# A change to a kernel

A Trainium2 kernel in raw Bass. Each change is traced through the code before it is run; then its result is given, and at the end why.

## The inputs

The reference program's inputs, by name, type and shape:

~~~text
x: float32 [4, 256, 256]
ctx_2048: float32 [4, 1601, 256]
pos_BxS2: int32 [4, 1601]
itok_BxS_4096_4607: int32 [4, 256]
mask_BxS2_bk0: bool [4, 1601]
L0_attn_qn_g: float32 [256]
L0_attn_qn_b: float32 [256]
L0_attn_kvn_g: float32 [256]
L0_attn_kvn_b: float32 [256]
L0_attn_Wq: float32 [256, 256]
L0_attn_bq: float32 [256]
L0_attn_Wkv: float32 [256, 512]
L0_attn_bkv: float32 [512]
L0_attn_Wo: float32 [256, 256]
L0_attn_bo: float32 [256]
L0_attn_ln_g: float32 [16]
L0_attn_ln_b: float32 [16]
L0_ffn_w_fc: float32 [1024, 256]
L0_ffn_w_proj: float32 [256, 1024]
L1_attn_norm_scale: float32 [256]
L1_attn_conv_w: float32 [256, 1, 4]
L1_attn_conv_b: float32 [256]
L1_attn_in_proj_w: float32 [768, 256]
L1_attn_dt_bias: float32 [256]
L1_attn_head_mix: float32 [16, 16]
L1_attn_out_proj_w: float32 [256, 256]
L1_xattn_Wq: float32 [2048, 256]
L1_xattn_Wk: float32 [512, 256]
L1_xattn_Wv: float32 [512, 256]
L1_xattn_Wo: float32 [256, 2048]
L1_xattn_q_norm_w: float32 [128]
L1_xattn_k_norm_w: float32 [128]
L1_ffn_w_gate: float32 [256, 8]
L1_ffn_wi_0: float32 [8, 256, 128]
L1_ffn_wi_1: float32 [8, 256, 128]
L1_ffn_wo: float32 [8, 128, 256]
~~~

## The kernel

This version passes the check below. Parts that the changes do not touch are left out, as marked.

~~~python
import math
from contextlib import ExitStack
import numpy as np
import concourse.bass as bass
from concourse import mybir
ALU = mybir.AluOpType
ACT = mybir.ActivationFunctionType
F32 = mybir.dt.float32
BF16 = mybir.dt.bfloat16
F16 = mybir.dt.float16
I32 = mybir.dt.int32
U32 = mybir.dt.uint32
U8 = mybir.dt.uint8
AX_X = mybir.AxisListType.X
P = 128
BATCH, SEQ, DM = 4, 256, 256
QT = SEQ // P
TILES = BATCH * QT
TOK = BATCH * SEQ
DC = DM // P
# ... lines 21 to 40 left out
    def sem(self, name):
        s = self.ctx.enter_context(self.nc.semaphore(f"{self.name}_{name}"))
        self.numbers.append(s.num)
        return s
# ... lines 45 to 71 left out
def self_attention(nc, x, const, w):
    with Stage(nc, "self") as st:
        sb, sem = st.sb, st.sem
        ps = st.banks()
# ... lines 76 to 101 left out
        turn = sb("turn", [P, TILES, 2, HD0 // 2])
# ... lines 103 to 114 left out
        inv = sb("inv", [P, P])
# ... lines 116 to 121 left out
        xn_ready, xt_ready, qin_ready, kvin_ready = sem("xn_ready"), sem("xt_ready"), sem("qin_ready"), sem("kvin_ready")
# ... lines 123 to 129 left out
        with nc.Block() as block:
# ... lines 131 to 182 left out
            def _(ve):
# ... lines 184 to 194 left out
                link(nc.vector.reciprocal(size[:, 0, :], size[:, 0, :]))
# ... lines 196 to 198 left out
                link(nc.vector.reciprocal(rs[:, 2, :], rs[:, 1, :]))
                for t in range(TILES):
                    nc.vector.tensor_scalar(xn[:, t, :], x[:, t, :], mean_var[:, t, 0:1], rs[:, 2, t:t + 1],
                                            ALU.subtract, ALU.mult).then_inc(xn_ready, 1)
                nc.vector.tensor_copy(ident_b[:], ident[:]).then_inc(ident_ready, 1)
                ve.wait_ge(loaded, 16 * 14)
                for b in range(BATCH):
                    ve.wait_ge(xt_ready, b + 1)
# ... lines 207 to 210 left out
                def waves_of(t):
# ... lines 212 to 215 left out
                    nc.vector.tensor_tensor(by_cos[:], qk_v, turn[:, t, 0, :].unsqueeze(1).unsqueeze(3).to_broadcast(wide), ALU.mult)
                    nc.vector.tensor_tensor(by_sin[:], qk_v, turn[:, t, 1, :].unsqueeze(1).unsqueeze(3).to_broadcast(wide),
# ... lines 218 to 232 left out
                def invert(t):
# ... lines 234 to 236 left out
                    nc.vector.reciprocal(hinv[:, t % 2, :], hstat[:, t % 2, 3, :]).then_inc(hinv_ready, 1)
# ... lines 238 to 244 left out
                def mask(u):
# ... lines 246 to 248 left out
                    for t in range(QT):
                        span = slice(t * P, t * P + (t + 1) * P)
# ... lines 251 to 254 left out
                def normalise(u):
                    b, g = divmod(u, GROUPS)
                    ve.wait_ge(pv_done, u + 1)
                    link(nc.vector.reciprocal(inv[:], ps[:, 3, P:2 * P]))
                    nc.vector.tensor_tensor(att[:, g, b * P:(b + 1) * P], ps[:, 3, 0:P], inv[:], ALU.mult).then_inc(att_ready, 1)
# ... lines 260 to 275 left out
            def _(ac):
# ... lines 277 to 282 left out
                for b in range(BATCH):
                    for t in range(QT * b, QT * (b + 1)):
                        last = nc.scalar.activation(turn[:, t], wave[:, :, t % QT, :], ACT.Identity, scale=size[:, 2, t:t + 1])
# ... lines 286 to 298 left out
                def copy_turned(t):
                    ac.wait_ge(padded_t, t + 1)
                    bank = ps[:, 2 * (t % 2):2 * (t % 2) + 2, :].rearrange("p a (g n) -> p a g n", g=4)
                    nc.scalar.copy(q_t[:, :, t * P:(t + 1) * P], bank[:, 0])
                    nc.scalar.copy(k_t[:, :, t * P:(t + 1) * P], bank[:, 1]).then_inc(qkt_ready, 1)
                def take_values(t):
                    ac.wait_ge(qkv_ready, t + 1)
                    nc.scalar.copy(v[:, HD0 + t * HEADS * PAD:HD0 + (t + 1) * HEADS * PAD].rearrange("p (h d) -> p h d", h=HEADS)[:, :, 0:HD0], ps[:, 6 + t % 2, 0:DM].rearrange("p (h d) -> p h d", h=HEADS)).then_inc(v_taken, 1)
# ... lines 307 to 314 left out
                def exponent(u):
                    ac.wait_ge(lowered, QT * (u + 1))
                    flat = sm[:, u % 3].rearrange("p i n -> p (i n)")
                    nc.scalar.activation(flat, flat, ACT.Exp, scale=float(HD0) ** -0.5).then_inc(probs_ready, 1)
                def copy_pt(u):
# ... lines 320 to 322 left out
                    nc.scalar.copy(p_t[:, u % 2, :], ps[:, 0:3, :].rearrange("p a n -> p (a n)")).then_inc(pt_ready, 1)
# ... lines 324 to 329 left out
            def _(pe):
                for b in range(BATCH):
                    pe.wait_ge(xn_ready, 2 * b + 2)
# ... lines 333 to 336 left out
                    last.then_inc(xt_ready, 1)
                def project(t):
# ... lines 339 to 343 left out
                    tok = slice(t * P, (t + 1) * P)
                    for dst, src, wt, bias in ((ps[:, 4 + t % 2, 0:DM], qin_t, w_qk[:, :, 0:DM], b_qk[0:1, 0:DM]),
                                               (ps[:, 4 + t % 2, DM:2 * DM], kvin_t, w_qk[:, :, DM:2 * DM], b_qk[0:1, DM:2 * DM]),
                                               (ps[:, 6 + t % 2, 0:DM], kvin_t, w_v, b_v[0:1, :])):
                        for c in range(DC):
                            nc.tensor.matmul(dst, src[:, c, tok], wt[:, c, :], start=(c == 0), stop=False)
# ... lines 350 to 371 left out
                def score(u):
# ... lines 373 to 375 left out
                    for t in range(QT):
                        for i in range(4):
                            rows = slice(PAD * i, PAD * (i + 1))
# ... lines 379 to 381 left out
                def turn_probs(u):
# ... lines 383 to 385 left out
                    for i in range(4):
                        for t in range(QT):
                            for c in range(t + 1):
                                to = i * SEQ + t * P if c == 0 else 4 * SEQ + i * P
                                last = nc.tensor.transpose(ps[:, to // 512, to % 512:to % 512 + P],
# ... lines 391 to 442 left out
def memory_attention(nc, x, const, a, w, kept):
    with Stage(nc, "memory") as st:
        sb, sem = st.sb, st.sem
        ps = st.banks()
# ... lines 447 to 458 left out
        xn_t = [sb(f"xn_t_{part}", [P, DC, TOK], BF16) for part in ("hi", "lo")]
# ... lines 460 to 472 left out
        xn_ready, xt_ready, xnt_hi, xnt_lo = sem("xn_ready"), sem("xt_ready"), sem("xnt_hi"), sem("xnt_lo")
        scores_ready, masked_ready, shift_ready, probs_ready = sem("scores_ready"), sem("masked_ready"), sem("shift_ready"), sem("probs_ready")
        turned, pt_hi, pt_lo, pv_done, added = sem("turned"), sem("pt_hi"), sem("pt_lo"), sem("pv_done"), sem("added")
# ... lines 476 to 496 left out
        def turned_probs(t, g):
            n = TURNS * t + g
            if g < TURNS - 1:
                return ps[:, 4 + n % 2, :].rearrange("p (c n) -> p c n", c=4), slice(0, P), slice(0, 4)
            return ps[0:CTX_REST, 4 + n % 2, 0:P].unsqueeze(1), slice(0, CTX_REST), slice(0, 1)
        with nc.Block() as block:
            @block.sync
            def _(sp):
# ... lines 505 to 516 left out
                def piece(i):
                    if i >= 1:
                        sp.wait_ge(piece_lo, i)
                    to = kept["raw"][:].rearrange("p (c n) -> p c n", c=DC) if i < 2 else kept["raw"][:]
                    sp.dma_start(to, piece_src(i)).then_inc(piece_loaded, 16)
# ... lines 522 to 568 left out
            def _(ve):
# ... lines 570 to 573 left out
                for t in range(TILES):
                    nc.vector.tensor_scalar(xn[:, t, :], x[:, t, :], mean_var[:, t, 0:1], rs[:, 1, t:t + 1],
                                            ALU.subtract, ALU.mult).then_inc(xn_ready, 1)
                for b in range(BATCH):
                    ve.wait_ge(xnt_hi, b + 1)
                    tok = slice(b * SEQ, (b + 1) * SEQ)
                    nc.vector.tensor_tensor(xn_t[1][:, :, tok], ps[:, 4 + b, :].rearrange("p (c n) -> p c n", c=DC), xn_t[0][:, :, tok],
                                            ALU.subtract).then_inc(xnt_lo, 1)
# ... lines 582 to 598 left out
                def add_read(t):
                    ve.wait_ge(probs_ready, t + 1)
                    nc.vector.tensor_scalar(seen[:, t:t + 1], mx[:, t:t + 1], MASKED / 2, None, ALU.is_gt)
                    link(nc.vector.reciprocal(gain[:, t:t + 1], sums[:, t:t + 1]))
# ... lines 603 to 635 left out
            def _(ac):
                def turned_high(b):
# ... lines 638 to 640 left out
                    nc.scalar.copy(ctx_t[0][:, b % 2], raw_t[:, b % 2]).then_inc(turned_hi, 1)
                def plain_high(b):
# ... lines 643 to 645 left out
                    nc.scalar.copy(ctx[0][:, b % 2], raw[:, b % 2]).then_inc(plain_hi, 1)
                def exponent(t):
                    ac.wait_ge(shift_ready, t + 1)
                    if t >= 2:
                        ac.wait_ge(turned, TURNS * (t - 1))
                    nc.scalar.activation(probs[:, t % 2, :], masked[:], ACT.Exp, bias=shift[:, t:t + 1], scale=SCALE,
                                         accum_out=sums[:, t:t + 1]).then_inc(probs_ready, 1)
                def high(t, g):
                    n = TURNS * t + g
                    part, rows, some = turned_probs(t, g)
                    ac.wait_ge(turned, n + 1)
                    if n >= 2:
                        ac.wait_ge(pv_done, n - 1)
                    nc.scalar.copy(p_t[0][rows, n % 2, some, :], part).then_inc(pt_hi, 1)
                def piece_high(i):
                    ac.wait_ge(piece_loaded, 16 * (i + 1))
                    nc.scalar.copy(piece_part(i, 0), piece_raw(i)).then_inc(piece_hi, 1)
                turned_high(0)
                for b in range(BATCH):
                    ac.wait_ge(xt_ready, b + 1)
                    nc.scalar.copy(xn_t[0][:, :, b * SEQ:(b + 1) * SEQ], ps[:, 4 + b, :].rearrange("p (c n) -> p c n", c=DC)).then_inc(xnt_hi, 1)
# ... lines 667 to 681 left out
            def _(pe):
                for b in range(BATCH):
                    pe.wait_ge(xn_ready, 2 * b + 2)
# ... lines 685 to 688 left out
                    last.then_inc(xt_ready, 1)
                pe.wait_ge(xnt_lo, BATCH)
                def score(t):
# ... lines 692 to 696 left out
                    for i, (s, n) in enumerate(CHUNKS):
                        for one, two in TERMS:
                            for c in range(DC):
                                last = nc.tensor.matmul(ps[:, i, 0:n], xn_t[one][:, c, t * P:(t + 1) * P], ctx_t[two][:, b % 2, c, s:s + n],
                                                        start=(one == two and c == 0), stop=(one == 1 and c == DC - 1))
                    last.then_inc(scores_ready, 1)
                def turn(t, g):
# ... lines 704 to 711 left out
                    last.then_inc(turned, 1)
# ... lines 713 to 727 left out
                for t in range(TILES):
                    pe.wait_ge(probs_ready, t + 1)
                    turn(t, 0)
                    turn(t, 1)
# ... lines 732 to 734 left out
                    turn(t, 2)
                    read(t, 1)
                    turn(t, 3)
                    read(t, 2)
                    read(t, 3)
def ternary_ffn(nc, x, const, a):
    with Stage(nc, "ffn") as st:
        sb, sem = st.sb, st.sem
        ps = st.banks()
# ... lines 744 to 782 left out
        with nc.Block() as block:
# ... lines 784 to 806 left out
            def _(ve):
# ... lines 808 to 811 left out
                for s in range(2):
                    tiles = range(HALF_TILES * s, HALF_TILES * (s + 1))
                    some = slice(tiles.start, tiles.stop)
# ... lines 815 to 819 left out
                    link(nc.vector.reciprocal(top[:, 1, some], top[:, 0, some]))
# ... lines 821 to 828 left out
                nc.vector.reciprocal(per_size[:], per_size[:]).then_inc(sizes_known, 1)
# ... lines 830 to 832 left out
                def ternary(i):
                    flat = tern[i][:].rearrange("p c n -> p (c n)")
                    nc.vector.tensor_scalar(below[:, i], raw[i][:], per_size[:, i:i + 1], -0.5, ALU.mult, ALU.is_lt)
                    link(nc.vector.tensor_scalar(flat, raw[i][:], per_size[:, i:i + 1], 0.5, ALU.mult, ALU.is_gt))
                    return nc.vector.tensor_tensor(flat, flat, below[:, i], ALU.subtract)
                ternary(0).then_inc(fc_ready, 1)
                ve.wait_ge(fc_ready, 1)
                for b in range(BATCH):
                    ve.wait_ge(hi_ready, b + 1)
                    tok = slice(b * SEQ, (b + 1) * SEQ)
                    nc.vector.tensor_tensor(rows_lo[:, :, tok], ps[:, 4 + b, :].rearrange("p (c n) -> p c n", c=DC),
                                            rows_hi[:, :, tok], ALU.subtract).then_inc(lo_ready, 1)
                ternary(1).then_inc(proj_ready, 1)
                def quantise(t):
# ... lines 847 to 849 left out
                    link(nc.vector.reciprocal(htop[:, 1, t:t + 1], htop[:, 0, t:t + 1]))
# ... lines 851 to 879 left out
            def _(ac):
# ... lines 881 to 884 left out
                for b in range(BATCH):
                    ac.wait_ge(rows_t, b + 1)
                    nc.scalar.copy(rows_hi[:, :, b * SEQ:(b + 1) * SEQ],
# ... lines 888 to 905 left out
                def high(t):
# ... lines 907 to 909 left out
                    nc.scalar.copy(h_hi[:, t % 2], ps[:, 4:6, :].rearrange("p a (c n) -> p (a c) n", n=P)).then_inc(hhi_ready, 1)
# ... lines 911 to 922 left out
            def _(pe):
# ... lines 924 to 934 left out
                def up(t):
                    if t >= 2:
                        pe.wait_ge(h_ready, t - 1)
                    tok = slice(t * P, (t + 1) * P)
                    for n in range(2):
                        for k, (part, c) in enumerate((part, c) for part in (rows_hi, rows_lo) for c in range(DC)):
                            last = nc.tensor.matmul(ps[:, 2 * (t % 2) + n, :], part[:, c, tok], tern[0][:, c, n * 512:(n + 1) * 512],
                                                    start=(k == 0), stop=(k == 3))
                    last.then_inc(up_ready, 1)
                def turn(t):
# ... lines 945 to 967 left out
                for t in range(TILES):
                    turn(t)
# ... lines 970 to 976 left out
def gated_scan(nc, x, const, a, w, kept, first_row):
    with Stage(nc, "scan") as st:
        sb, sem = st.sb, st.sem
        ps = st.banks()
# ... lines 981 to 1018 left out
        xr_ready, xt_ready, scaled, conv_done, xs_ready = sem("xr_ready"), sem("xt_ready"), sem("scaled"), sem("conv_done"), sem("xs_ready")
# ... lines 1020 to 1024 left out
        xn_ready, normed_added = sem("xn_ready"), sem("normed_added")
# ... lines 1026 to 1028 left out
        def pair(j):
            return ps[:, 2 * (j % 4):2 * (j % 4) + 2, :].rearrange("p a n -> p (a n)")
        def projected(c, name):
            return pair(PROJECTED.index((c, name)))
# ... lines 1033 to 1038 left out
        with nc.Block() as block:
# ... lines 1040 to 1051 left out
            def _(gp):
# ... lines 1053 to 1075 left out
                gp.wait_ge(xn_ready, TILES)
# ... lines 1077 to 1087 left out
            def _(ve):
# ... lines 1089 to 1098 left out
                for h in range(2):
                    rows = slice(PAIR_ROWS * h, PAIR_ROWS * (h + 1))
# ... lines 1101 to 1114 left out
                for t in range(TILES):
                    nc.vector.tensor_scalar(xn[:, t, :], x[:, t, :], mean_var[:, t, 0:1], rs[:, 3, t:t + 1],
                                            ALU.subtract, ALU.mult).then_inc(xn_ready, 1)
# ... lines 1118 to 1178 left out
                for c in range(DC):
                    ve.wait_ge(mixed, c + 1)
                    ve.wait_ge(gate_ready, c + 1)
                    nc.vector.tensor_tensor(y[:, c, :], pair(c), gate[:, c, :], ALU.mult).then_inc(y_ready, 1)
# ... lines 1183 to 1187 left out
            def _(ac):
# ... lines 1189 to 1192 left out
                for b in range(BATCH):
                    ac.wait_ge(xt_ready, b + 1)
# ... lines 1195 to 1198 left out
                for h in range(2):
                    for c in range(DC):
                        rows = slice(PAIR_ROWS * h, PAIR_ROWS * (h + 1))
# ... lines 1202 to 1205 left out
                nc.scalar.copy(in_t[0][:, :, 0:CTX], ctx_t[:]).then_inc(ctx_hi, 1)
# ... lines 1207 to 1228 left out
            def _(pe):
                for b in range(BATCH):
# ... lines 1231 to 1235 left out
                    last.then_inc(xt_ready, 1)
# ... lines 1237 to 1279 left out
QH, KVH, HD = 16, 4, 128
REP = QH // KVH
KEYS = SEQ + CTX
KT = QT + CTX_TILES
QCOLS = REP * SEQ
# ... lines 1285 to 1289 left out
HALVES = 2
HALF = QCOLS // HALVES
STEPS = HALVES * KT
GROUPS = BATCH * KVH
ALL = GROUPS * STEPS
UNITS = QT + NCH
EVERY = STEPS // UNITS
# ... lines 1297 to 1314 left out
def piece_slot(g, m):
    return m * 26 // PIECES - 30 if g == 0 else STEPS * (g - 1) - 4 + m * STEPS // PIECES
def pieces_in(slot):
    return [(g, m) for g in range(GROUPS) for m in range(PIECES) if piece_slot(g, m) == slot]
def sides_in(slot):
    g, late = divmod(slot, STEPS)
    found = []
    if 0 <= g + 1 < GROUPS:
        found += {26: [("turn", g + 1, 0)], 27: [("spread", g + 1, 0)], 28: [("spread", g + 1, 1)]}.get(late, [])
    if 1 <= g <= GROUPS:
        found += {2: [("sum", g - 1, 0)], 3 if g < GROUPS else 5: [("sum", g - 1, 1)]}.get(late, [])
    return found
def outs_in(slot):
    g, late = divmod(slot, STEPS)
# ... lines 1329 to 1332 left out
def chunk_keys_free(g, chunk):
    return STEPS * g + min(HALVES * 4 * (chunk + 1), STEPS)
def ctx_span(chunk):
    first = max(4 * chunk - QT, 0)
    return slice(first * P, min((4 * chunk + 4 - QT) * P, CTX))
def half_tables(engine, tab, gain, cos, sin, s):
    cols, n = slice(s * H2, (s + 1) * H2), cos.shape[1]
    other = slice((1 - s) * H2, (2 - s) * H2)
# ... lines 1341 to 1353 left out
    return engine.activation(cos, turns, ACT.Sin, scale=-1.0, bias=half_pi)
def cross_attention(nc, x, const, a, w, kept, first_row, experts):
    with Stage(nc, "cross") as keep:
# ... lines 1357 to 1368 left out
        with Stage(nc, "cross_w") as st:
# ... lines 1370 to 1376 left out
            with nc.Block() as block:
# ... lines 1378 to 1385 left out
                def _(ac):
                    ac.wait_ge(rs_ready, 1)
                    nc.scalar.activation(rs[:, 1, :], rs[:, 0, :], ACT.Sqrt).then_inc(rs_done, 1)
                    for b in range(BATCH):
                        ac.wait_ge(row_t, b + 1)
                        nc.scalar.copy(own_t[0][:, :, b * SEQ:(b + 1) * SEQ], ps[:, b, :].rearrange("p (c n) -> p c n", c=DC)).then_inc(own_hi, 1)
# ... lines 1392 to 1401 left out
                def _(ve):
# ... lines 1403 to 1408 left out
                    link(nc.vector.reciprocal(rs[:, 2, :], rs[:, 1, :]))
# ... lines 1410 to 1412 left out
                    for b in range(BATCH):
                        ve.wait_ge(own_hi, b + 1)
                        tok = slice(b * SEQ, (b + 1) * SEQ)
                        nc.vector.tensor_tensor(own_t[1][:, :, tok], ps[:, b, :].rearrange("p (c n) -> p c n", c=DC),
                                                own_t[0][:, :, tok], ALU.subtract)
        cross_stream(nc, x, const, a, w, experts, w_q, w_kv, w_o, k_gain, q_gain, freq, ones, own, half, own_t, in_t, ctx_t,
                     where, where_f, angle, turns, sin, k_tab, q_tab)
def cross_stream(nc, x, const, a, w, experts, w_q, w_kv, w_o, k_gain, q_gain, freq, ones, own, half, own_t, in_t, ctx_t,
                 where, where_f, angle, turns, sin, k_tab, q_tab):
    with Stage(nc, "stream") as st:
        sb, sem = st.sb, st.sem
        ps = st.banks()
# ... lines 1425 to 1441 left out
        flat = sb("flat", [8, P], BF16)
        shift_all = sb("shift_all", [P, 2, QCOLS], BF16)
        lowered = sb("lowered", [P, 3, HALF])
        p32 = sb("p32", [P, 4, HALF])
        acc = sb("acc", [P, 2, QCOLS])
        inv = sb("inv", [P, REP * QT])
# ... lines 1448 to 1454 left out
        turned, hi_ready, lo_ready = sem("turned"), sem("hi_ready"), sem("lo_ready")
        piece_ready, piece_taken, shift_ready = sem("piece_ready"), sem("piece_taken"), sem("shift_ready")
        side_ready, side_taken = sem("side_ready"), sem("side_taken")
        scored, lowered_ready, p32_ready, acc_ready, weighed = (sem(s) for s in ("scored", "lowered_ready", "p32_ready", "acc_ready", "weighed"))
# ... lines 1459 to 1464 left out
        SLOTS = range(-AHEAD, ALL + 14)
        piece_at = {item: n for n, item in enumerate(item for s in SLOTS for item in pieces_in(s))}
        side_at = {item: n for n, item in enumerate(item for s in SLOTS for item in sides_in(s))}
# ... lines 1468 to 1482 left out
        for item in parts:
# ... lines 1484 to 1490 left out
        def part_tiles(u, n):
            g, i, chunk = unit(u)
            return slice(0, REP) if i < QT else slice(2 * n, min(2 * n + 2, width(u)))
# ... lines 1494 to 1514 left out
        for s in SLOTS:
            for items, n, step in (([("turn", u) for u in turns_in(s)], 0, 1), (sides_in(s), 1, 1), ([("out",) + o for o in outs_in(s)], 2, QT)):
# ... lines 1517 to 1520 left out
        with nc.Block() as block:
# ... lines 1522 to 1544 left out
            def _(pe):
# ... lines 1546 to 1582 left out
                def wait_bank(item):
                    for released, n in zip((lo_ready, side_taken, added), bank6_before[item]):
                        if n:
                            pe.wait_ge(released, n)
                def turn(u):
                    pe.wait_ge(normed_ready, u + 1)
                    wait_bank(("turn", u))
                    for h in range(width(u)):
                        last = nc.tensor.transpose(ps[:, 6, h * P:(h + 1) * P], normed[:, h, :], const["ident"][:])
                    last.then_inc(turned, 1)
                def piece(item):
# ... lines 1594 to 1599 left out
                    elif piece_at[item] >= 3:
# ... lines 1601 to 1603 left out
                def score(step):
                    g, j = divmod(step, STEPS)
# ... lines 1606 to 1609 left out
                    if step >= 2:
                        pe.wait_ge(lowered_ready, step - 1)
# ... lines 1612 to 1617 left out
                def weigh(step):
                    g, j = divmod(step, STEPS)
# ... lines 1620 to 1628 left out
                def side(item):
                    kind, g, n = item
                    wait_bank(item)
                    if kind == "turn":
                        pe.wait_ge(shift_ready, g + 1)
                        nc.tensor.matmul(ps[0:8, 6, 0:P], shift[:], const["ident_b"][:], start=True, stop=True).then_inc(side_ready, 1)
                    elif kind == "spread":
                        for c in range(4):
                            last = nc.tensor.matmul(ps[:, 6, c * P:(c + 1) * P], own[:, 4 * n + c, :], flat[:], start=True, stop=True)
                        last.then_inc(side_ready, 1)
                    elif kind == "sum":
                        pe.wait_ge(acc_ready, STEPS * (g + 1) - 1 + n)
                        for c in range(4 * n, 4 * n + 4):
                            last = nc.tensor.matmul(ps[:, 6, c:c + 1], acc[:, g % 2, c * P:(c + 1) * P], ones[:], start=True, stop=True)
                        last.then_inc(side_ready, 1)
                def project_out(g, n):
                    if g < GROUPS - 1:
                        wait_bank(("out", g, n))
                    else:
                        pe.wait_ge(taken, len(parts))
                        pe.wait_ge(piece_taken, len(piece_at))
                        pe.wait_ge(lowered_ready, ALL)
# ... lines 1651 to 1658 left out
                for slot in SLOTS:
# ... lines 1660 to 1671 left out
                    for u in turns_in(slot):
                        turn(u)
                    for item in sides_in(slot):
                        side(item)
# ... lines 1676 to 1678 left out
            def _(ac):
                wave_step = chain(ac, act_step)
                def exponent(step):
                    r = rows_of(step % STEPS // HALVES)
                    ac.wait_ge(lowered_ready, step + 1)
# ... lines 1684 to 1695 left out
                        last = nc.scalar.activation(squares[:, h, :], heads[:, h - some.start, :], ACT.Square, accum_out=ss[:, u % 2, h:h + 1])
                    last.then_inc(squared, 1)
                def vary(u, n):
                    heads = slice(0, width(u))
                    if u == 0:
                        ac.wait_ge(eps_ready, 1)
                    else:
                        ac.wait_ge(rms_ready, max(u - 1, 1))
                    ac.wait_ge(squared, part_at[(u, n)] + 1)
                    nc.scalar.activation(var[:, u % 2, heads], ss[:, u % 2, heads], ACT.Identity, bias=eps[:, 0:1],
                                         scale=1.0 / HD).then_inc(var_ready, 1)
                def take_values(u, n):
                    g, i, chunk = unit(u)
                    tiles = tiles_of(chunk)[part_tiles(u, n)]
                    if g >= 2:
                        ac.wait_ge(weighed, STEPS * (g - 2) + HALVES * tiles.stop)
                    nc.scalar.copy(v[:, g % 2, tiles.start:tiles.stop, :], projected_values(u, n)).then_inc(v_taken, 1)
                def high(u):
                    g, i, chunk = unit(u)
                    ac.wait_ge(turned, u + 1)
                    if i < QT:
                        if g >= 3:
                            ac.wait_ge(scored, STEPS * (g - 2))
                    elif g >= 2:
                        ac.wait_ge(scored, chunk_keys_free(g - 2, chunk))
                    nc.scalar.copy(place(0, u), turned_heads(u)).then_inc(hi_ready, 1)
                def att_high(g, n):
                    ac.wait_ge(weighed, STEPS * (g + 1) - HALVES + n + 1)
                    if g >= 1:
                        ac.wait_ge(out_ready, REP * g)
                    nc.scalar.copy(att[0][:, 2 * n:2 * n + 2, :], ps[:, 2 + n, :].rearrange("p (h q) -> p h q", h=2)).then_inc(att_hi, 1)
                for slot in SLOTS:
                    if 0 <= slot < ALL:
                        exponent(slot)
                    g, late = divmod(slot, STEPS)
                    if 1 <= g <= GROUPS and late < HALVES:
                        att_high(g - 1, late)
                    for u in units_at(slot, 2):
                        square(u, 0)
                        if unit(u)[1] >= QT:
                            take_values(u, 0)
                        else:
                            vary(u, 0)
                    for u in units_at(slot, 4):
                        if unit(u)[1] >= QT:
                            square(u, 1)
                            take_values(u, 1)
                            vary(u, 1)
                    for u in turns_in(slot):
                        high(u)
                    if g == GROUPS - 1 and late == 8:
                        ac.wait_ge(pair_loaded, 48)
                        ac.wait_ge(projected, len(parts))
                        nc.scalar.copy(in_t[0][:].rearrange("p c n -> p (c n)")[:, 0:1536],
                                       ctx_t[:].rearrange("p c n -> p (c n)")[:, 0:1536]).then_inc(pair_hi, 1)
                    if 0 <= g < KVH and late == 8:
                        ac.wait_ge(wo_loaded, 16 * (g + 1))
                        nc.scalar.copy(w_o[0][:, REP * g:REP * (g + 1), :], raw_o[:]).then_inc(wo_hi, 1)
                    for b in range(1, BATCH):
                        for c in range(NCH):
                            if slot == last_use(b, QT + c) + 5:
                                ac.wait_ge(ctx_loaded, 16 * b)
                                ac.wait_ge(projected, part_at[(UNITS * (KVH * b - 1) + QT + c, 1)] + 1)
                                nc.scalar.copy(in_t[0][:, :, ctx_span(c)], ctx_t[:, :, ctx_span(c)]).then_inc(ctx_hi, 1)
                        if slot == last_use(b, 0) - 22:
                            ac.wait_ge(angle_ready, b)
                            waves(wave_step, nc.scalar, sin[:], cos[:], angle[:], turns[:], const["half_pi"][:]).then_inc(waves_ready, 1)
            @block.gpsimd
            def _(gp):
                angle_link = chain(gp, pool_step)
                nc.gpsimd.memset(eps[:], 1e-6).then_inc(eps_ready, 1)
                def accumulate(step):
                    g, j = divmod(step, STEPS)
                    t, n = divmod(j, HALVES)
                    r, cols = rows_of(t), slice(n * HALF, (n + 1) * HALF)
                    gp.wait_ge(p32_ready, step + 1)
                    if t == 0:
                        if g >= 2:
                            gp.wait_ge(side_ready, side_at[("sum", g - 2, 0)] + 1)
# ... lines 1775 to 1778 left out
                def add_up(u):
                    n = width(u)
                    gp.wait_ge(taken, part_at[(u, 0 if unit(u)[1] < QT else 1)] + 1)
                    for s in range(2):
                        to, of = slice(s * H2, (s + 1) * H2), slice((1 - s) * H2, (2 - s) * H2)
                        last = nc.gpsimd.tensor_tensor(by_cos[:, u % 2, 0:n, to], by_cos[:, u % 2, 0:n, to], by_sin[:, u % 2, 0:n, of], ALU.add)
                    last.then_inc(summed, 1)
                def normalise(u):
# ... lines 1787 to 1791 left out
                    if u >= 1:
                        gp.wait_ge(turned, u)
                    nc.gpsimd.tensor_tensor(normed[:, 0:n], by_cos[:, u % 2, 0:n], bcast(rms[:, u % 2, 0:n], 2, HD),
                                            ALU.mult).then_inc(normed_ready, 1)
                for slot in SLOTS:
# ... lines 1797 to 1802 left out
                    for b in range(1, BATCH):
# ... lines 1804 to 1815 left out
                        for c in range(NCH):
                            tiles = slice(tiles_of(c).start, tiles_of(c).stop)
# ... lines 1818 to 1823 left out
            def _(ve):
                link = chain(ve, dve_step)
                angle_link = chain(ve, angle_step)
                def lower(step):
                    g, j = divmod(step, STEPS)
                    t, n = divmod(j, HALVES)
                    r = rows_of(t)
                    if t == 0:
                        ve.wait_ge(side_taken, side_at[("spread", g, n)] + 1)
# ... lines 1833 to 1835 left out
                    nc.vector.tensor_tensor(lowered[0:r, step % 3, :], ps[0:r, step % 2, :], shift_all[0:r, g % 2, n * HALF:(n + 1) * HALF],
                                            ALU.add).then_inc(lowered_ready, 1)
# ... lines 1838 to 1853 left out
                        else:
                            ve.wait_ge(k_tab_ready, 2 * (NCH * (b - 1) + chunk + 1))
                    ve.wait_ge(squared, part_at[(u, n)] + 1)
                    if i >= QT:
                        ve.wait_ge(v_taken, keys_at[(u, n)] + 1)
                    if u >= 2:
                        ve.wait_ge(normed_ready, u - 1)
                    if i < QT:
                        tab = [bcast(f[:, i, :], 1, REP) for f in q_tab]
                    else:
                        tiles = tiles_of(chunk)[some]
                        tab = [f[:, tiles.start:tiles.stop, :] for f in k_tab]
                    nc.vector.tensor_tensor(by_cos[:, u % 2, some], heads, tab[0], ALU.mult)
                    nc.vector.tensor_tensor(by_sin[:, u % 2, some], heads, tab[1], ALU.mult).then_inc(taken, 1)
                def low(u):
                    ve.wait_ge(hi_ready, u + 1)
                    nc.vector.tensor_tensor(place(1, u), turned_heads(u), place(0, u), ALU.subtract).then_inc(lo_ready, 1)
                def att_low(g, n):
                    ve.wait_ge(att_hi, HALVES * g + n + 1)
                    heads = slice(2 * n, 2 * n + 2)
                    nc.vector.tensor_tensor(att[1][:, heads, :], ps[:, 2 + n, :].rearrange("p (h q) -> p h q", h=2), att[0][:, heads, :],
                                            ALU.subtract).then_inc(att_lo, 1)
                def side(item):
                    kind, g, n = item
                    ve.wait_ge(side_ready, side_at[item] + 1)
                    if kind == "turn":
                        nc.vector.tensor_copy(flat[:], ps[0:8, 6, 0:P]).then_inc(side_taken, 1)
                    elif kind == "spread":
                        nc.vector.tensor_copy(shift_all[:, g % 2, n * HALF:(n + 1) * HALF], ps[:, 6, :]).then_inc(side_taken, 1)
                    elif kind == "sum":
                        nc.vector.reciprocal(inv[:, 4 * n:4 * n + 4], ps[:, 6, 4 * n:4 * n + 4]).then_inc(side_taken, 1)
                        ve.wait_ge(side_taken, side_at[item] + 1)
                def add_out(g, n):
                    done = REP * g + n
                    ve.wait_ge(out_ready, done + 1)
                    if done >= 1:
                        ve.wait_ge(added, QT * done)
                    for q in range(QT):
                        tok = QT * (g // KVH) + q
                        nc.vector.scalar_tensor_tensor(x[:, tok, :], ps[:, out_bank(g, n), q * DM:(q + 1) * DM], inv[:, QT * n + q:QT * n + q + 1],
                                                       x[:, tok, :], ALU.mult, ALU.add).then_inc(added, 1)
                for slot in SLOTS:
                    if 0 <= slot < ALL:
                        lower(slot)
                    g, late = divmod(slot, STEPS)
                    if 1 <= g <= GROUPS and 1 <= late <= HALVES:
                        att_low(g - 1, late - 1)
                    for u in turns_in(slot - 1):
                        low(u)
                    for item in pieces_in(slot):
                        reduce_piece(item)
                    for u in units_at(slot, 3):
                        rotate(u, 0)
                    for u in units_at(slot, 6):
                        if unit(u)[1] >= QT:
                            rotate(u, 1)
                    for item in sides_in(slot):
                        side(item)
                    for item in outs_in(slot):
                        add_out(*item)
                    if g == GROUPS - 1 and late in (12, 15, 18):
                        some = slice(512 * (late // 3 - 4), 512 * (late // 3 - 3))
                        ve.wait_ge(pair_hi, 1)
                        nc.vector.tensor_tensor(in_t[1][:].rearrange("p c n -> p (c n)")[:, some], ctx_t[:].rearrange("p c n -> p (c n)")[:, some],
                                                in_t[0][:].rearrange("p c n -> p (c n)")[:, some], ALU.subtract).then_inc(pair_lo, 1)
                    if 0 <= g < KVH and late in (17, 22):
                        some = slice(0, 2) if late == 17 else slice(2, 4)
                        ve.wait_ge(wo_hi, g + 1)
                        nc.vector.tensor_tensor(w_o[1][:, REP * g:REP * (g + 1)][:, some], raw_o[:, some], w_o[0][:, REP * g:REP * (g + 1)][:, some],
                                                ALU.subtract).then_inc(wo_lo, 1)
                    for b in range(1, BATCH):
                        at = slot - last_use(b, 0) + 34
                        if at == 0:
                            ve.wait_ge(turns_ready, b)
                            if b >= 2:
                                ve.wait_ge(waves_ready, b - 1)
                            angle_link(nc.vector.tensor_scalar(turns[:], angle[:], 1.0 / (2.0 * math.pi), ROUND, ALU.mult, ALU.add))
                        if at == 1:
                            angle_link(nc.vector.tensor_scalar(turns[:], turns[:], ROUND, None, ALU.subtract))
                        if 2 <= at < 5:
                            angle_link(nc.vector.scalar_tensor_tensor(angle[:], turns[:], -TWO_PI[at - 2], angle[:], ALU.mult, ALU.add))
                        if at == 5:
                            nc.vector.tensor_scalar(angle[:], angle[:], 3.1415925, -3.1415925, ALU.min, ALU.max).then_inc(angle_ready, 1)
# ... lines 1937 to 1941 left out
def expert_ffn(nc, x, const, a, w, first_row):
    with Stage(nc, "moe") as st:
        sb, sem = st.sb, st.sem
        ps = st.banks()
        E, M = 8, 128
        PAIRS = [slice(e, e + 2) for e in range(0, E, 2)]
# ... lines 1948 to 1952 left out
        number = sb("number", [P, E])
        stats = sb("stats", [P, TILES, 6])
        mean_var = sb("mean_var", [P, TILES, 2])
        rs = sb("rs", [P, 6, TILES])
        half = sb("half", [P, TILES])
        xn = sb("xn", [P, TILES, DM])
        xn_t = sb("xn_t", [P, DC, TOK])
        xn_part = [sb(f"xn_t_{part}", [P, DC, TOK], BF16) for part in ("hi", "lo")]
        logits = sb("logits", [P, TILES, E])
        best = sb("best", [P, TILES, E])
        which = sb("which", [P, TILES, E], U32)
        which_f = sb("which_f", [P, TILES, E])
        two = sb("two", [P, 3, TILES])
        hit = sb("hit", [P, 2, TILES, E])
        share = sb("share", [P, TILES, E])
        act = sb("act", [P, 2, 512])
        inner = sb("inner", [P, 2, 512])
        inner_part = [sb(f"inner_{part}", [P, 2, TOK], BF16) for part in ("hi", "lo")]
        first = [first_pair(tile[:]) for tile in first_row["in_t"]]
        def up_weights(part, i, e, c):
            return first[part][0][i][:, e, c, :] if e < 2 else w_up[part][i][:, e, c, :]
        def down_weights(part, e):
            return first[part][1][:, e, :] if e < 2 else w_down[part][:, e, :]
        gate_loaded, pair_loaded = sem("gate_loaded"), [sem(f"pair_loaded{p}") for p in range(len(PAIRS))]
        pair_hi, pair_lo = sem("pair_hi"), sem("pair_lo")
        dve_step, rs_ready, rs_done = sem("dve_step"), sem("rs_ready"), sem("rs_done")
        xn_ready, xt_ready, xnt_ready, xnt_lo = sem("xn_ready"), sem("xt_ready"), sem("xnt_ready"), sem("xnt_lo")
        logits_ready, diff_ready, exp_ready = sem("logits_ready"), sem("diff_ready"), sem("exp_ready")
        up_ready, act_ready, inner_ready, inner_hi, inner_lo = sem("up_ready"), sem("act_ready"), sem("inner_ready"), sem("inner_hi"), sem("inner_lo")
        down_ready, added = sem("down_ready"), sem("added")
        with nc.Block() as block:
            @block.sync
            def _(sp):
                sp.dma_start(w_gate[:], w["w_gate"].rearrange("(c p) n -> p c n", p=P)).then_inc(gate_loaded, 16)
                sp.dma_start(number[:], a["c_number"].partition_broadcast(P)).then_inc(gate_loaded, 16)
                for p, pair in list(enumerate(PAIRS))[1:]:
                    for i in range(2):
                        sp.dma_start(raw_up[i][:, pair], w[f"wi_{i}"][pair].rearrange("e (c p) m -> p e c m", p=P)).then_inc(pair_loaded[p], 16)
                    sp.dma_start(raw_down[:, pair], w["wo"][pair].rearrange("e p n -> p e n")).then_inc(pair_loaded[p], 16)
            @block.gpsimd
            def _(gp):
                nc.gpsimd.memset(half[:], -0.5).then_inc(rs_done, 1)
                gp.wait_ge(rs_done, 1)
                def pair_rest(p):
                    pair = PAIRS[p]
                    gp.wait_ge(pair_loaded[p], 48)
                    gp.wait_ge(pair_hi, p)
                    for i in range(2):
                        nc.gpsimd.tensor_tensor(w_up[1][i][:, pair], raw_up[i][:, pair], w_up[0][i][:, pair], ALU.subtract)
                    nc.gpsimd.tensor_tensor(w_down[1][:, pair], raw_down[:, pair], w_down[0][:, pair], ALU.subtract).then_inc(pair_lo, 1)
                gp.wait_ge(rs_ready, 1)
                nc.gpsimd.tensor_tensor(rs[:, 1, :], rs[:, 0, :], half[:], ALU.pow).then_inc(rs_done, 1)
                pair_rest(1)
# ... lines 2006 to 2014 left out
            def _(ve):
# ... lines 2016 to 2019 left out
                for t in range(TILES):
                    nc.vector.tensor_scalar(xn[:, t, :], x[:, t, :], mean_var[:, t, 0:1], rs[:, 1, t:t + 1],
                                            ALU.subtract, ALU.mult).then_inc(xn_ready, 1)
                for b in range(BATCH):
                    ve.wait_ge(xnt_ready, b + 1)
                    tok = slice(b * SEQ, (b + 1) * SEQ)
                    nc.vector.tensor_tensor(xn_part[1][:, :, tok], ps[:, b, :].rearrange("p (c n) -> p c n", c=DC), xn_part[0][:, :, tok],
                                            ALU.subtract).then_inc(xnt_lo, 1)
# ... lines 2028 to 2048 left out
                link(nc.vector.reciprocal(two[:, 1, :], two[:, 1, :]))
                link(nc.vector.tensor_tensor(two[:, 2, :], two[:, 0, :], two[:, 1, :], ALU.mult))
                for i in range(2):
                    last = nc.vector.tensor_tensor(hit[:, i], bcast(number[:], 1, TILES), bcast(which_f[:, :, i], 2, E), ALU.is_equal)
                link(last)
                for i in range(2):
                    last = nc.vector.tensor_tensor(hit[:, i], hit[:, i], bcast(two[:, 1 + i, :], 2, E), ALU.mult)
                link(last)
                link(nc.vector.tensor_tensor(share[:], hit[:, 0], hit[:, 1], ALU.add))
                for e in range(E):
                    if e + 1 < E:
                        multiply(e + 1)
                    for t in range(TILES):
                        j = TILES * e + t
                        ve.wait_ge(down_ready, j + 1)
                        if e >= 1:
                            ve.wait_ge(added, j + 1 - TILES)
                        nc.vector.scalar_tensor_tensor(x[:, t, :], ps[:, 4 + t % 4, 0:DM], share[:, t, e:e + 1], x[:, t, :],
                                                       ALU.mult, ALU.add).then_inc(added, 1)
            @block.scalar
            def _(ac):
                def pair_high(p):
                    pair = PAIRS[p]
                    ac.wait_ge(pair_loaded[p], 48)
                    for i in range(2):
                        nc.scalar.copy(w_up[0][i][:, pair], raw_up[i][:, pair])
                    nc.scalar.copy(w_down[0][:, pair], raw_down[:, pair]).then_inc(pair_hi, 1)
                for b in range(BATCH):
                    tok = slice(b * SEQ, (b + 1) * SEQ)
                    turned = ps[:, b, :].rearrange("p (c n) -> p c n", c=DC)
                    ac.wait_ge(xt_ready, b + 1)
                    nc.scalar.copy(xn_part[0][:, :, tok], turned)
                    nc.scalar.copy(xn_t[:, :, tok], turned).then_inc(xnt_ready, 1)
                def gate(e):
                    for n in range(2):
                        j = 2 * e + n
                        ac.wait_ge(up_ready, j + 1)
                        if j >= 2:
                            ac.wait_ge(inner_ready, j - 1)
                        nc.scalar.activation(act[:, n, :], ps[:, 2 * n, :], ACT.Silu).then_inc(act_ready, 1)
                def high(e):
                    for n in range(2):
                        j = 2 * e + n
                        ac.wait_ge(inner_ready, j + 1)
                        if e >= 2:
                            ac.wait_ge(down_ready, TILES * (e - 1))
                        nc.scalar.copy(inner_part[0][:, e % 2, n * 512:(n + 1) * 512], inner[:, n, :]).then_inc(inner_hi, 1)
                gate(0)
                pair_high(1)
                high(0)
                ac.wait_ge(diff_ready, 1)
                nc.scalar.activation(two[:, 0, :], two[:, 0, :], ACT.Exp).then_inc(exp_ready, 1)
                for e in range(1, E):
                    gate(e)
                    if e in (1, 2):
                        pair_high(e + 1)
                    high(e)
            @block.tensor
            def _(pe):
                terms = [(one, two, c) for one, two in ((0, 0), (0, 1), (1, 0)) for c in range(DC)]
                for b in range(BATCH):
                    pe.wait_ge(xn_ready, 2 * b + 2)
                    for c in range(DC):
                        for q in range(QT):
                            last = nc.tensor.transpose(ps[:, b, c * SEQ + q * P:c * SEQ + (q + 1) * P],
                                                       xn[:, b * QT + q, c * P:(c + 1) * P], const["ident"][:])
                    last.then_inc(xt_ready, 1)
                def up(e):
                    if e % 2 == 0 and e >= 2:
                        pe.wait_ge(pair_lo, e // 2)
                    for n in range(2):
                        if e == 0:
                            pe.wait_ge(xnt_lo, 2 * n + 2)
                        else:
                            pe.wait_ge(inner_ready, 2 * e - 1 + n)
                        for i in range(2):
                            for k, (one, two, c) in enumerate(terms):
                                last = nc.tensor.matmul(ps[:, 2 * n + i, :], up_weights(one, i, e, c), xn_part[two][:, c, n * 512:(n + 1) * 512],
                                                        start=(k == 0), stop=(k == 3 * DC - 1))
                        last.then_inc(up_ready, 1)
                up(0)
                pe.wait_ge(gate_loaded, 32)
                for t in range(TILES):
                    for c in range(DC):
                        last = nc.tensor.matmul(ps[:, 4, t * E:(t + 1) * E], xn_t[:, c, t * P:(t + 1) * P], w_gate[:, c, :],
                                                start=(c == 0), stop=(c == DC - 1))
                last.then_inc(logits_ready, 1)
                for e in range(E):
                    if e + 1 < E:
                        up(e + 1)
                    if e == 0:
                        pe.wait_ge(diff_ready, 1)
                    pe.wait_ge(inner_lo, 2 * e + 2)
                    for t in range(TILES):
                        j = TILES * e + t
                        if j >= 4:
                            pe.wait_ge(added, j - 3)
                        for one, two in ((0, 0), (0, 1), (1, 0)):
                            last = nc.tensor.matmul(ps[:, 4 + t % 4, 0:DM], inner_part[one][:, e % 2, t * P:(t + 1) * P], down_weights(two, e),
# ... lines 2148 to 2151 left out
    w.update(cos=a["c_self_cos"], sin=a["c_self_sin"], causal=a["c_self_causal"], x=a["x"], ident=a["c_ident"])
# ... lines 2153 to 2163 left out
def first_pair(tile):
    flat = tile.rearrange("p c n -> p (c n)")
    ups = [flat[:, i * 512:(i + 1) * 512].rearrange("p (e c m) -> p e c m", e=2, c=DC) for i in range(2)]
    return ups, flat[:, 1024:1536].rearrange("p (e n) -> p e n", e=2)
# ... lines 2168 to 2195 left out
def constants():
# ... lines 2197 to 2206 left out
    for n, f in (("cos", np.cos), ("sin", np.sin)):
        c["c_self_" + n] = f(ang).astype(np.float32).reshape(QT, P, HD0 // 2).transpose(1, 0, 2).copy()
# ... lines 2209 to 2214 left out
    c["c_scan_cos"] = np.cos(ang).astype(np.float32)[:, ch % 8].T.copy()
# ... lines 2216 to 2241 left out
def kernel(**inputs):
# ... lines 2243 to 2247 left out
    for name, value in {**layouts(inputs), **constants()}.items():
        v = np.ascontiguousarray(value)
        arrays[f"in_{name}"] = v
        args[name] = nc.dram_tensor(f"in_{name}", v.shape, mybir.dt.from_np(v.dtype), kind="ExternalInput").ap()
    out = nc.dram_tensor("out_0", (BATCH, SEQ, DM), F32, kind="ExternalOutput").ap()
# ... lines 2253 to 2255 left out
~~~

## The check

Each version is built for the chip and then run in the instruction-level simulator with its race detector on. The run must end, and the outputs must be finite and agree with the reference within bounds. A version can fail by a data race, a semaphore race, a deadlock, NaN or inf, wrong values, a read of memory that it has not written, or a refusal by the build. The simulator fills memory that was never written with NaN and refuses most reads of bytes that still belong to an earlier tile.

## Change 1, to the kernel above

~~~diff
--- before.py
+++ after.py
@@ -1976,7 +1976,7 @@
         gate_loaded, pair_loaded = sem("gate_loaded"), [sem(f"pair_loaded{p}") for p in range(len(PAIRS))]
         pair_hi, pair_lo = sem("pair_hi"), sem("pair_lo")
         dve_step, rs_ready, rs_done = sem("dve_step"), sem("rs_ready"), sem("rs_done")
-        xn_ready, xt_ready, xnt_ready, xnt_lo = sem("xn_ready"), sem("xt_ready"), sem("xnt_ready"), sem("xnt_lo")
+        xn_ready, xt_ready, xnt_ready, xnt_full, xnt_lo = sem("xn_ready"), sem("xt_ready"), sem("xnt_ready"), sem("xnt_full"), sem("xnt_lo")
         logits_ready, diff_ready, exp_ready = sem("logits_ready"), sem("diff_ready"), sem("exp_ready")
         up_ready, act_ready, inner_ready, inner_hi, inner_lo = sem("up_ready"), sem("act_ready"), sem("inner_ready"), sem("inner_hi"), sem("inner_lo")
         down_ready, added = sem("down_ready"), sem("added")
@@ -2073,12 +2073,14 @@
                     for i in range(2):
                         nc.scalar.copy(w_up[0][i][:, pair], raw_up[i][:, pair])
                     nc.scalar.copy(w_down[0][:, pair], raw_down[:, pair]).then_inc(pair_hi, 1)
-                for b in range(BATCH):
-                    tok = slice(b * SEQ, (b + 1) * SEQ)
-                    turned = ps[:, b, :].rearrange("p (c n) -> p c n", c=DC)
-                    ac.wait_ge(xt_ready, b + 1)
-                    nc.scalar.copy(xn_part[0][:, :, tok], turned)
-                    nc.scalar.copy(xn_t[:, :, tok], turned).then_inc(xnt_ready, 1)
+                def take_row(to, b):
+                    return nc.scalar.copy(to[:, :, b * SEQ:(b + 1) * SEQ], ps[:, b, :].rearrange("p (c n) -> p c n", c=DC))
+                for pair in ((0, 1), (2, 3)):
+                    for b in pair:
+                        ac.wait_ge(xt_ready, b + 1)
+                        take_row(xn_part[0], b).then_inc(xnt_ready, 1)
+                    for b in pair:
+                        take_row(xn_t, b).then_inc(xnt_full, 1)
                 def gate(e):
                     for n in range(2):
                         j = 2 * e + n
@@ -2119,6 +2121,7 @@
                     for n in range(2):
                         if e == 0:
                             pe.wait_ge(xnt_lo, 2 * n + 2)
+                            pe.wait_ge(xnt_full, 2 * n + 2)
                         else:
                             pe.wait_ge(inner_ready, 2 * e - 1 + n)
                         for i in range(2):
~~~

### Trace

1. The diff in order.
 - Hunk 1 adds one semaphore, `xnt_full`, to stage "moe".
 - Hunk 2 rewrites the ScalarE loop over `b`. `xnt_ready` is now raised after the copy into `xn_part[0]`. The copies into `xn_t` move to the end of each pair of rows and raise `xnt_full`. Buffers: `xn_part[0]`, `xn_t`, PSUM banks 0 to 3.
 - Hunk 3 adds `pe.wait_ge(xnt_full, 2 * n + 2)` in `up(0)`, beside the wait on `xnt_lo`.

2. Semaphore counts. `xnt_ready` receives one increment per `b`, 4 in all, from ScalarE alone. `xnt_full` also receives 4, from ScalarE alone. VectorE waits for `xnt_ready` 1, 2, 3, 4. TensorE waits for `xnt_full` 2 and 4. Every target is reachable. `sem()` appends the number to `self.numbers`, as for every other semaphore of the stage. The new semaphore has a single raising engine, so no second source can meet its wait.

3. Deadlock question. ScalarE needs `xt_ready` 1 and 2, then 3 and 4. Those come from TensorE transposes, which wait only on `xn_ready` 2, 4, 6, 8. VectorE raises `xn_ready` eight times before its first `xnt_ready` wait. TensorE's four transpose groups all come before `up(0)`, so the new wait cannot hold back a transpose that ScalarE needs. No cycle appears.

4. Index check of `take_row`. For `b = 0` the destination is `to[:, :, 0:256]`, shape [128, 2, 256]. The source is `ps[:, 0, :]` split into 2 by 256, the same shape. For `b = 3` the destination columns are 768:1024 and the bank is 3. Bytes and operands equal the removed copies. ScalarE may read PSUM and write SBUF, and nothing new is illegal. The loop name `pair` is local to the scalar function, and `pair_high` sets its own `pair`.

5. Does VectorE read `xn_part[0]` before it is written? Its subtract reads `xn_part[0][:, :, tok]` after `ve.wait_ge(xnt_ready, b + 1)`. The increment is attached to `take_row(xn_part[0], b)`, the very copy that writes those columns. At b = 0 value 1 covers columns 0:256; at b = 3 value 4 covers 768:1024. This data dependence is held.

6. Does TensorE overwrite a bank still being read? In `up(0)`, n = 0 writes banks 0 and 1 with `ps[:, 2 * n + i, :]`. It waits for `xnt_lo` 2 (VectorE finished banks 0 and 1) and `xnt_full` 2 (both `xn_t` copies of the first pair finished). n = 1 writes banks 2 and 3 after values 4 and 4. Both readers are covered in each trip. The added TensorE wait closes this suspicion.

7. Are the router's operands ready? The matmuls into bank 4 read `xn_t` for all eight tiles. TensorE issues them after `up(0)`, and so after `xnt_full` 4. The fourth `xn_t` copy carries that increment. `up(0)` itself reads `xn_part` at `n * 512:(n + 1) * 512`, covered by `xnt_lo` 2 and 4, which follow `xnt_ready` 2 and 4.

8. ScalarE against VectorE on PSUM banks, first pair. The ScalarE order is: copy hi from bank 0 (`xnt_ready` 1), copy hi from bank 1 (`xnt_ready` 2), copy `xn_t` from bank 0, copy `xn_t` from bank 1. VectorE runs its subtract on bank 0 after value 1 and on bank 1 after value 2. Before the change, `xnt_ready` sat on the second ScalarE copy of the bank, so ScalarE had left bank b when VectorE entered. Now the `xn_t` read of bank 0 comes after value 1 is raised. Does anything order it with VectorE's subtract on bank 0? ScalarE has no wait on `xnt_lo` between the two loops, and VectorE has no wait on `xnt_full` among the printed lines before the subtract. Nothing orders the pair.

9. Can the distance of one copy keep them apart in time? By the Trainium skill's "VectorE: DVE Perf Modes" cycle table, a PSUM to SBUF instruction of 512 elements costs about (172 + 512)/1.2 = 570 ns on ScalarE and (120 + 512)/0.96 = 658 ns on VectorE. Count from the start of the first hi copy, with bank 1 already transposed. VectorE holds bank 0 from about 570 to 1228 ns. ScalarE starts the `xn_t` read of bank 0 at about 1140 ns. VectorE then holds bank 1 from about 1228 to 1886 ns, and ScalarE reads bank 1 from about 1710 ns. Both overlap under this estimate, though a late second transpose could part them for bank 0. The interleaving offers spacing but no order.

10. Last pair. At b = 2 and 3 the same happens on banks 2 and 3: `xnt_ready` 3 and 4 let VectorE in, while the `xn_t` copies of banks 2 and 3 are still to come. VectorE may also trail from the first pair, which shifts its reads further into ScalarE's second loop.

11. Do two reads count? The Trainium skill's "PSUM — Partial Sum Buffer" says that any two engines on one bank and 32-partition quadrant at the same time raise PSUM_COLLISION, and it names ScalarE read with VectorE read as measured. Colliding readers mostly get wrong data. Both accesses here cover all 128 partitions, so all four quadrants are shared. The fault is a bank conflict between reads.

12. Neighbouring ScalarE work. `gate(0)` reads bank 0 after `up_ready` 1, and `up(0)` follows `xnt_lo` 2, so those later bank reads are ordered after VectorE's subtracts. The conflict is confined to the four `xn_t` copies.

13. Weighing. Semaphore counts, data dependences and the bank overwrite hold. The `xn_t` copy of bank b and VectorE's subtract on bank b have no order in any of the four rows. The missing order exists on every schedule, and the timing estimate gives actual overlap. The doubt left is whether the detector counts two reads of one bank. The forecast is a race report on a PSUM bank shared by ScalarE and VectorE.

Verdict before the run: it fails with a data race (chance of passing: 22 in 100).

### Result

The version failed with a data race.

~~~text
PsumBankConflict: PSUM bank conflict (core 0): Activation READ(moe_banks) and the earlier DVE READ(moe_banks) both use PSUM bank 0, partitions 0-31, and nothing orders them: the earlier instruction is DVE instruction #2559 and engine Activation is only synchronized with DVE instructions through #2554.
Prior Instruction I-23092 : DVE TensorTensor wait:S[moe_xnt_ready]>=1 out=[dt.bfloat16@moe_xn_t_lo_set:[[2048, 128], [1024, 2], [1, 256]]] in=[dt.float32@moe_banks_set:[[4096, 128], [1, 512]], dt.bfloat16@moe_xn_t_hi_set:[[2048, 128], [1024, 2], [1, 256]]] op=AluOpType.subtract  update:S[moe_xnt_lo]++1
Current Instruction I-23375 : ACT TensorCopy out=[dt.float32@moe_xn_t_set:[[2048, 128], [1024, 2], [1, 256]]] in=[dt.float32@moe_banks_set:[[4096, 128], [1, 512]]]  update:S[moe_xnt_full]++1
~~~

## Trying a fix

Step 8 found it: Activation I-23375 is `take_row(xn_t, b)` on bank 0, DVE I-23092 (#2559) is the subtract behind `xnt_ready` 1, and Activation is synchronized only through #2554. Each `xn_t` copy must wait for that row's `xnt_lo`, which keeps the early `xnt_ready`.

~~~diff
--- before.py
+++ after.py
@@ -2081,4 +2081,5 @@
                         take_row(xn_part[0], b).then_inc(xnt_ready, 1)
                     for b in pair:
+                        ac.wait_ge(xnt_lo, b + 1)
                         take_row(xn_t, b).then_inc(xnt_full, 1)
                 def gate(e):
~~~

`xnt_lo` b + 1 arrives when the subtract on bank b completes, so both readers of each bank are ordered in all four rows. That subtract needs only `xnt_ready` b + 1, raised before the new wait, so no cycle forms. VectorE alone raises `xnt_lo`, in row order, and totals stay at 4. TensorE's waits remain reachable. The remaining risk is a second fault behind the first, perhaps in a left-out line, and it looks small. Chance of passing: 94 in 100.

The patched version passed the check.

The pass confirms that waiting for `xnt_lo` b + 1 before each `xn_t` copy satisfies the race detector and ends without deadlock; the patched version was not run on a chip. The patch cures the fault. It keeps the early `xnt_ready` and the paired copies, and gives up the overlap of a bank's `xn_t` copy with its subtract. The second pair's high copies now also queue behind the subtract on bank 1.

## Why change 1 failed

The rule is the detector's: the accesses of two engines to one bank and quadrant must be ordered, even when both read; the Trainium skill's "PSUM — Partial Sum Buffer" agrees that the two may not overlap. Before the change, `xnt_ready` sat on the second ScalarE copy of bank b, so VectorE entered behind both reads. A chip would be harmed when the reads overlap; that is not run.

The trace in hindsight. The forecast was right, and step 8 decided it. The estimate in step 9 recounts to overlaps of 88 ns on bank 0 (1140 to 1228) and 176 ns on bank 1 (1710 to 1886); no chip run confirms it. The doubt in step 13 is settled: the detector does report two reads of one bank. The message names bank 0 only, so the same fault on banks 1 to 3 follows from the code; the patched version puts the wait before all four copies, and no run tested one row alone.

To carry over. When a copy is moved behind the increment that used to follow it, check every engine that the increment releases for use of the same PSUM bank and 32-partition quadrant, even when both accesses are reads; if it uses them and nothing else orders the two accesses, add a wait.
